# A change to a kernel

A Trainium2 kernel in raw Bass. Each change is traced through the code before it is run; then its result is given, and at the end why.

## The inputs

The reference program's inputs, by name, type and shape:

~~~text
x: float32 [6250, 256]
src: int32 [100000]
dst: int32 [100000]
L0_gnn_W: float32 [256, 256]
L0_gnn_att_src: float32 [8, 32]
L0_gnn_att_dst: float32 [8, 32]
L0_gnn_bias: float32 [256]
L0_mix_wq: float32 [256, 256]
L0_mix_bq: float32 [256]
L0_mix_wk: float32 [256, 256]
L0_mix_bk: float32 [256]
L0_mix_wv: float32 [256, 256]
L0_mix_bv: float32 [256]
L0_mix_wo: float32 [256, 256]
L0_mix_bo: float32 [256]
L0_ffn_Wr: float32 [256, 8]
L0_ffn_br: float32 [8]
L0_ffn_W1: float32 [8, 256, 512]
L0_ffn_b1: float32 [8, 512]
L0_ffn_W2: float32 [8, 512, 256]
L0_ffn_b2: float32 [8, 256]
L0_ffn_gamma: float32 [256]
L0_ffn_beta: float32 [256]
~~~

## The kernel

This version passes the check below. Parts that the changes do not touch are left out, as marked.

~~~python
from contextlib import ExitStack
import concourse.bass as bass
from concourse import mybir
F32 = mybir.dt.float32
I32 = mybir.dt.int32
BF16 = mybir.dt.bfloat16
ALU = mybir.AluOpType
ACT = mybir.ActivationFunctionType
AX_X = mybir.AxisListType.X
P = 128
N, D = 6250, 256
HEADS, FH = 8, 32
EDGES = 100000
EXPERTS, HIDDEN, TOPK = 8, 512, 2
LN_EPS = 1e-5
NORM_EPS = 1e-6
SLOPE = 0.2
# ... lines 18 to 24 stand in the diff
LAST = N - (NT - 1) * P
ROW = D + HEADS
C = D // P
HW = D + 2 * HEADS
QUAD = 4
# ... lines 30 to 42 left out
PAIRS = NT // 2
FJ = HIDDEN // P
EJ = TOPK * FJ
PAD_DST = NP - 1
assert STEPS == BODIES * BODY and NT % 16 == 1 and BODIES >= 2 * PAIRS + 4 and CL % 16 == 0
def gps_layer(nc, x, src, dst, gW, g_as, g_ad, g_bias, wq, bq, wk, bk, wv, bv, wo, bo, Wr, br, W1, b1, W2, b2,
              gamma, beta, out, table, src_pad, dst_pad, asrc_tab, smax_tab, xn_d, xa_d, dst_rows, spread):
    with ExitStack() as ctx:
        def sb(name, shape, dt=F32):
            return ctx.enter_context(nc.sbuf_tensor(name, shape, dt))
        def sem(name):
            return ctx.enter_context(nc.semaphore(name))
        bank = [ctx.enter_context(nc.psum_tensor(f"bank{i}", [P, 512], F32)) for i in range(8)]
        xT = sb("xT", [P, C * NP])
        xTv = xT[:].rearrange("p (c n) -> p c n", c=C)
        acc = sb("acc", [P, NT * ROW])
        accx = acc[:, 0:NT * D].rearrange("p (n f) -> p n f", f=D)
        accv = acc[:].rearrange("p (n f) -> p n f", f=ROW)
        aa = sb("aa", [P, NT * 24])
        aav = aa[:].rearrange("p (n k) -> p n k", k=24)
        mr = sb("mr", [P, NT * 2])
        mrv = mr[:].rearrange("p (n k) -> p n k", k=2)
        ident = sb("ident", [P, P])
        iota_f = sb("iota_f", [P, P])
        ones = sb("ones", [P, P])
        zeros = sb("zeros", [P, D])
        headmask = sb("headmask", [P, P])
        kbmask = sb("kbmask", [P, C, HEADS])
        wg = sb("wg", [P, C, HW])
        wqs, wks, wvs, wos = (sb(n, [P, C, D]) for n in ("wqs", "wks", "wvs", "wos"))
        bks, bvs, bos, gbs, bsum = (sb(n, [1, D]) for n in ("bks", "bvs", "bos", "gbs", "bsum"))
        brs = sb("brs", [1, EXPERTS])
        bqs = sb("bqs", [P, C])
        gam = sb("gam", [P, D])
        bet = sb("bet", [P, D])
        wrs = sb("wrs", [P, C, EXPERTS])
        brow_aa = sb("brow_aa", [1, SW], I32)
        brow_acc = sb("brow_acc", [1, SW], I32)
        dl = sb("dl", [P, SW])
        srci = sb("srci", [P, SW], I32)
        idx = sb("idx", [P, BODY], I32)
        kb = sb("kb", [P, C, HEADS])
        m_sb = sb("m_sb", [P, C, D])
# ... lines 86 to 93 stand in the diff
        at = [0]
        def area(size, parts=P, ints=False):
            a = at[0]
            at[0] += size
            assert at[0] <= WORK, at[0]
            return (worki if ints else work)[0:parts, a:a + size]
        ld_i, ld_f = area(WHOLE, 1, True), area(WHOLE, 1)
        before, stepk, moved = area(WHOLE, NB), area(SW, NB), area(SW, NB)
        kcol, bcol, tcol, tcol_i = area(SC), area(SC), area(SC), area(SC, ints=True)
# ... lines 103 to 105 left out
        rows_i = area(2 * SW, ints=True).rearrange("p (k c e) -> p k c e", k=2, c=SC)
# ... lines 107 to 109 left out
        mv = [area(16).rearrange("p (t k) -> p t k", k=2) for _ in range(2)]
        rstd = [area(8) for _ in range(2)]
        attb = area(2 * D).rearrange("p (k f) -> p k f", k=2)
        xs = [area(D) for _ in range(2)]
        xts = [area(D).rearrange("p (c n) -> p c n", c=C) for _ in range(2)]
# ... lines 115 to 117 left out
        sm = area(NT * HEADS).rearrange("p (n k) -> p n k", k=HEADS)
        at[0] = 0
        gath = area(BODY * ROW).rearrange("p (t f) -> p t f", f=ROW)
        oh = [area(QUAD * P).rearrange("p (t d) -> p t d", t=QUAD) for _ in range(4)]
        oht = [area(QUAD * P).rearrange("p (t e) -> p t e", t=QUAD) for _ in range(2)]
        away = [area(QUAD * P).rearrange("p (t d) -> p t d", t=QUAD) for _ in range(2)]
        dlr = area(BODY * P // 2).bitcast(BF16).rearrange("p (t e) -> p t e", t=BODY)
        et, el = area(QUAD * HEADS).rearrange("p (t k) -> p t k", t=QUAD), area(QUAD * HEADS).rearrange("p (t k) -> p t k", t=QUAD)
        eu = [area(QUAD * HEADS).rearrange("p (t k) -> p t k", t=QUAD) for _ in range(2)]
        ev = area(QUAD * HEADS).rearrange("p (t k) -> p t k", t=QUAD)
# ... lines 128 to 130 left out
        xr, xo = area(2 * D).rearrange("p (t f) -> p t f", f=D), area(2 * D).rearrange("p (t f) -> p t f", f=D)
        rq, rq2, rqx = area(16), area(16), area(2 * D)
        kvg, ksum = area(C * D).rearrange("p (m f) -> p m f", m=C), area(C)
        gT, kvm, ksr = area(C * D), area(C * P).rearrange("p (m f) -> p m f", m=C), area(D, 1)
        at[0] = 0
# ... lines 136 to 144 stand in the diff
        b2s = area(TOPK * D).rearrange("p (e f) -> p e f", e=TOPK)
        b2w = dl[:, 2 * D:3 * D]
        hT = area(EJ * 4 * P).rearrange("p (k n) -> p k n", k=EJ)
        zt, ot = ([area(D) for _ in range(2)] for _ in range(2))
        yb = [dl[:, D * k:D * k + D] for k in range(2)]
        st3, mv3 = area(6), area(2)
        const, ld, pads, padded, wts, w_att = (sem(n) for n in ("const", "ld", "pads", "padded", "weights", "w_att"))
        setup_dve, setup_pe, rows_got, watt = (sem(n) for n in ("setup_dve", "setup_pe", "rows_got", "watt"))
        x_in, x_rest = [sem(f"x_in{i}") for i in range(2)], sem("x_rest")
        rstd_made, rstd2_made, rstd3_made = (sem(n) for n in ("rstd_made", "rstd2_made", "rstd3_made"))
        stat, xs_made, xn_made, xs_turned, xts_out, xts_kept = (sem(n) for n in ("stat", "xs_made", "xn_made", "xs_turned", "xts_out", "xts_kept"))
        h_made, ht_out, aa_kept, xn_stored = (sem(n) for n in ("h_made", "ht_out", "aa_kept", "xn_stored"))
        stored = [sem(f"table_stored{i}") for i in range(2)]
        rows_turned, srci_made, shift_dve, shift_pe, sm_ready, shift_ready = (sem(n) for n in ("rows_turned", "srci_made", "shift_dve", "shift_pe", "sm_ready", "shift_ready"))
        gen_dve, gen_pe, gen_pool, gen_dma, gen_copy, gen_copy2, gen_got, gen_put, gen_scan, gen_done = (
            sem(n) for n in ("gen_dve", "gen_pe", "gen_pool", "gen_dma", "gen_copy", "gen_copy2", "gen_got", "gen_put",
                             "gen_scan", "gen_done"))
        acc_zero, seeded = sem("acc_zero"), sem("seeded")
        idx_staged, oh_made, oht_made, ad_made, eu_made, eu_pos, p_made, weighed, summed, added = (
            sem(n) for n in ("idx_staged", "oh_made", "oht_made", "ad_made", "eu_made", "eu_pos", "p_made",
                             "weighed", "summed", "added"))
        e_dve, away_made, dlr_used, ksum_added, dlb_made, dst_rows_out = (sem(n) for n in ("e_dve", "away_made", "dlr_used", "ksum_added", "dlb_made", "dst_rows_out"))
        dlr_in = [sem(f"dlr_in{j}") for j in range(4)]
        got = [sem(f"gathered{i}") for i in range(BODY)]
        xg_in, kx_out, k_made, k_out, phi_made, g_made = (sem(n) for n in ("xg_in", "kx_out", "k_made", "k_out", "phi_made", "g_made"))
        m_dve, m_pe = sem("m_dve"), sem("m_pe")
# ... lines 171 to 179 stand in the diff
        def field(a, ints=False):
            return (acc[:].bitcast(I32) if ints else acc[:])[0:CH, CL * a:CL * a + CL]
        score = acc[0:CH, 0:CL * HEADS].rearrange("p (j k) -> p j k", k=HEADS)
        f_step, f_dst, i_src, i_dst, i_to = field(8), field(9), field(10, True), field(11, True), field(12, True)
        gx = acc[0:CH, CL * 13:CL * 13 + 16 * HEADS].rearrange("p (j k) -> p j k", k=HEADS)
        gi = acc[:].bitcast(I32)[0:CH, CL * 13 + 128:CL * 13 + 144]
        ends = acc[0:CH, CL * 13 + 144:CL * 13 + 168].rearrange("p (a k) -> p a k", k=HEADS)
# ... lines 187 to 189 left out
        erow = acc[0:HEADS, CL * 13 + 184:CL * 13 + 184 + 3 * CH].rearrange("p (a c) -> p a c", a=3)
        crow = acc[0:HEADS, CL * 13 + 520:CL * 13 + 520 + 3 * CH].rearrange("p (a c) -> p a c", a=3)
        FAR = 65536.0
        def exact_maxima_pool(pool):
# ... lines 194 to 199 left out
            with nc.allow_non_contiguous_dma(reason="one number for each chunk"):
                pool.dma_start(i_next[0:CH - 1, :], dst_flat.rearrange("(p j) -> p j", j=CL)[1:CH, 0:1]).then_inc(gen_dma, 16)
            for t in (asrc_tab, smax_tab):
                pool.dma_start(t.rearrange("(n p) f -> p n f", p=P), aav[:, :, 0:HEADS]).then_inc(gen_dma, 16)
            pool.wait_ge(gen_dma, 80)
            pool.sem_inc(gen_pool, 1)
            with pool.Fori(0, CL // 16) as i:
                pool.tensor_copy(gi, i_src[:, bass.ds(16 * i, 16)]).then_inc(gen_copy, 1)
                pool.wait_ge(gen_copy, 2 * i + 1)
                settle(pool)
                for j in range(16):
                    pool.indirect_dma_start(out=gx[:, j, :], out_offset=None, in_=asrc_tab[:, :],
                                            in_offset=bass.IndirectOffsetOnAxis(ap=gi[:, j:j + 1], axis=0)).then_inc(gen_got, 16)
                pool.wait_ge(gen_got, 256 * i + 256)
                pool.tensor_copy(score[:, bass.ds(16 * i, 16), :], gx).then_inc(gen_copy, 1)
                pool.wait_ge(gen_copy, 2 * i + 2)
                settle(pool)
            pool.sem_inc(gen_pool, 1)
            pool.wait_ge(gen_done, 1)
            with pool.Fori(0, CL // 16) as i:
                pool.tensor_copy(gi, i_to[:, bass.ds(16 * i, 16)]).then_inc(gen_copy2, 1)
                pool.tensor_copy(gx, score[:, bass.ds(16 * i, 16), :]).then_inc(gen_copy2, 1)
                pool.wait_ge(gen_copy2, 2 * i + 2)
                settle(pool)
                for j in range(16):
                    pool.indirect_dma_start(out=smax_tab[:, :], out_offset=bass.IndirectOffsetOnAxis(ap=gi[:, j:j + 1], axis=0),
                                            in_=gx[:, j, :], in_offset=None, bounds_check=NP - 1, oob_is_err=False).then_inc(gen_put, 16)
# ... lines 227 to 230 left out
        def exact_maxima_pe(pe):
            pe.wait_ge(gen_dve, 6)
            for a in range(3):
                last = pe.matmul(bank[0][0:HEADS, a * CH:a * CH + CH], ends[:, a, :], ident[0:CH, 0:CH], start=True, stop=True)
            last.then_inc(gen_pe, 1)
            pe.wait_ge(gen_dve, 12)
            pe.matmul(bank[1][0:CH, 0:HEADS], crow[:, 2, :], ident[0:HEADS, 0:HEADS], start=True, stop=True).then_inc(gen_pe, 1)
        def exact_maxima_dve(dve, linker):
            then = linker(gen_dve)
# ... lines 240 to 244 left out
            then(dve.scalar_tensor_tensor(out=i_to, in0=f_step, scalar=FAR, in1=f_dst, op0=ALU.mult, op1=ALU.add))
# ... lines 246 to 248 left out
            then(dve.tensor_copy(ends[:, 1, :], f_dst[:, CL - 1:CL].broadcast_to([CH, HEADS])))
            dve.tensor_copy(ends[:, 2, :], f_dst[:, 0:1].broadcast_to([CH, HEADS]))
            then(dve.tensor_scalar(f_step, f_step, LOW, None, ALU.mult))
            for k in range(HEADS):
                last = dve.tensor_tensor_scan(score[:, :, k], f_step, score[:, :, k], LOW, ALU.add, ALU.max)
# ... lines 254 to 257 left out
            then(dve.tensor_copy(erow, bank[0][0:HEADS, 0:3 * CH].rearrange("p (a c) -> p a c", a=3)))
# ... lines 259 to 274 left out
        settled = sem("settled")
        def settle(eng):
            eng.sem_inc(settled, 1)
        def blocks_of(engine, starts, width, k, n):
            return nc.values_load_multi_w_load_instructions(
                starts[0:1, bass.ds(k, n)], engines=[engine], min_val=0, max_val=NB * width,
                skip_runtime_bounds_check_because="a block is the sum of NB comparisons, times width")[1]
        def rows_of(t, i, n=1):
            return t[bass.ds(i * P, n * P), :].rearrange("(n p) f -> p n f", p=P)
        @block.sync
        def _(sp):
            with nc.allow_non_contiguous_dma(reason="the last destination of each edge tile"):
# ... lines 287 to 289 left out
            for k, (a, b) in enumerate(((src, src_pad), (dst, dst_pad))):
# ... lines 291 to 299 left out
            with nc.allow_non_contiguous_dma(reason="256 numbers"):
                sp.dma_start(bqs[:], bq.rearrange("(c p) -> p c", p=P)).then_inc(wts, 16)
            for k, (t, w) in enumerate(((gam, gamma), (bet, beta))):
                sp.dma_start(t[:], w.rearrange("(a f) -> a f", a=1).broadcast_to([P, D])).then_inc(out_stored[k], 16)
            for k, w in enumerate((g_as, g_ad)):
                sp.dma_start(attb[:, k, :], w.rearrange("(a h) f -> a (h f)", a=1).broadcast_to([P, D])).then_inc(stored[k], 16)
            sp.dma_start(accx[:, 16:NT - 1, :], rows_of(x, 16, NT - 17)).then_inc(x_rest, 16)
            sp.wait_ge(const, CONSTS)
            sp.dma_start(accx[0:LAST, NT - 1, :], x[(NT - 1) * P:N, :]).then_inc(x_rest, 16)
            def store(u, h):
                g = 2 * u + h
                sp.wait_ge(ht_out, 8 * (g + 1) + 2)
                sp.dma_start(rows_of(table, 8 * g, 8), ht[:, 8 * h:8 * h + 8, 0:ROW]).then_inc(stored[h], 16)
                sp.wait_ge(xn_made, 8 * (g + 1))
                sp.dma_start(rows_of(xn_d, 8 * g, 8), accx[:, bass.ds(8 * g, 8), :]).then_inc(xn_stored, 16)
            with sp.Fori(0, 3) as u:
# ... lines 316 to 318 left out
            sp.dma_start(table[(NT - 1) * P:NP, :], ht[:, 0, 0:ROW]).then_inc(stored[0], 16)
# ... lines 320 to 330 left out
            def att(r, w=2):
# ... lines 332 to 342 left out
                sp.sem_inc(xo_free, 1)
            with sp.Fori(0, PAIRS) as r:
                kv(r)
            kv(PAIRS, 1)
            with sp.Fori(0, PAIRS) as r:
                att(r)
            att(PAIRS, 1)
            def p2(r, q, w=2):
                sp.wait_ge(x1_made, r + 1)
                if w == 2:
                    sp.dma_start(xa[q], rows_of(xa_d, 2 * r, 2)).then_inc(xa_in[q], 16)
                else:
                    sp.dma_start(xa[q][:, 0, :], xa_d[(NT - 1) * P:NP, :]).then_inc(xa_in[q], 16)
            with sp.Fori(0, PAIRS // 2) as u:
# ... lines 357 to 362 stand in the diff
                    sp.dma_start(out[bass.ds((2 * u + q) * P, P), :], ot[q]).then_inc(out_stored[q], 16)
            sp.wait_ge(out_made, NT + 2)
            sp.dma_start(out[(NT - 1) * P:N, :], ot[0][0:LAST, :]).then_inc(out_stored[0], 16)
            sp.wait_ge(out_stored[0], 16 * (PAIRS + 2))
            sp.wait_ge(out_stored[1], 16 * (PAIRS + 1))
        @block.gpsimd
        def _(pool):
            n = [0]
            def link(ins):
                n[0] += 1
                ins.then_inc(const, 1)
                pool.wait_ge(const, n[0])
            pool.memset(pad_i[:, 0, :], 0).then_inc(pads, 1)
            pool.memset(pad_i[:, 1, :], PAD_DST).then_inc(pads, 1)
            link(pool.memset(ones[:], 1.0))
            pool.memset(half[:], -0.5)
            link(pool.memset(zeros[:], 0.0))
            link(pool.memset(ident[:], 0.0))
            link(pool.affine_select(out=ident[:], in_=ident[:], compare_op=ALU.not_equal, fill=1.0, base=0,
                                    pattern=[[-1, P]], channel_multiplier=1))
            link(pool.iota(place[:], [[0, 1]], base=0, channel_multiplier=1, allow_small_or_imprecise_dtypes=True))
            link(pool.iota(bnum, [[0, 1]], base=1, channel_multiplier=1, allow_small_or_imprecise_dtypes=True))
            link(pool.iota(bthr, [[0, 1]], base=P, channel_multiplier=P, allow_small_or_imprecise_dtypes=True))
            link(pool.iota(stepk, [[1, SW]], base=0, channel_multiplier=0, allow_small_or_imprecise_dtypes=True))
            link(pool.iota(kcol, [[P, SC]], base=0, channel_multiplier=1, allow_small_or_imprecise_dtypes=True))
            link(pool.iota(iota_f[:], [[1, P]], base=0, channel_multiplier=0, allow_small_or_imprecise_dtypes=True))
            link(pool.memset(headmask[:], 0.0))
            for k in range(P // FH):
                last = pool.memset(headmask[FH * k:FH * k + FH, FH * k:FH * k + FH], 1.0)
            link(last)
            link(pool.memset(kbmask[:], 0.0))
# ... lines 394 to 404 stand in the diff
            def deviation(g, h, width=8):
                pool.wait_ge(stat, 3 * g + 3)
                pool.tensor_tensor(rstd[h][:, 0:width], mv[h][:, 0:width, 1], half[:, 0:width], ALU.pow).then_inc(rstd_made, 1)
            for k, t in enumerate((dst_pad, src_pad)):
                deviation(k, k)
# ... lines 410 to 412 left out
                for c in range(SC):
                    pool.indirect_dma_start(out=rows_i[:, 1 - k, c, :], out_offset=None, in_=t[:, :],
                                            in_offset=bass.IndirectOffsetOnAxis(ap=tcol_i[:, c:c + 1], axis=0)).then_inc(rows_got, 16)
            pool.wait_ge(wts, 16 * WEIGHTS)
            pool.tensor_add(bsum[:], bos[:], gbs[:]).then_inc(const, 1)
            def keep(i, j):
                pool.wait_ge(ht_out, i + 1 + 2)
                pool.tensor_copy(aav[:, bass.ds(i, 1), 0:16], ht[:, j:j + 1, D:HW]).then_inc(aa_kept, 1)
            pool.sem_inc(aa_kept, 16)
            with pool.Fori(0, 2) as u:
# ... lines 423 to 433 left out
            general = pool.value_load(flag[0:1, 0:1], min_val=0, max_val=1)
            with pool.If(general):
                exact_maxima_pool(pool)
            pool.sem_inc(sm_ready, 1)
            pool.wait_ge(stored[0], 16 * 5)
            pool.wait_ge(stored[1], 16 * 4)
            def gathers(i):
                for j in range(BODY):
                    if j % QUAD == 0:
                        pool.wait_ge(idx_staged, 4 * i + j // QUAD + 1)
                        pool.wait_ge(summed, BODY * i + j + QUAD)
                        settle(pool)
                    pool.indirect_dma_start(out=gath[:, j, :], out_offset=None, in_=table[:, :],
# ... lines 447 to 470 stand in the diff
                pool.wait_ge(yb_made, i + 1)
                pool.tensor_add(yb[q], yb[q], b2w).then_inc(yb_full, 1)
                pool.wait_ge(z_dve, 3 * i + 3)
                pool.tensor_tensor(mv3[:, 1:2], mv3[:, 1:2], half[:, 0:1], ALU.pow).then_inc(rstd3_made, 1)
# ... lines 475 to 480 left out
                pool.tensor_add(ot[q], zt[q], accv[:, bass.ds(i, 1), 0:D].rearrange("p a f -> p (a f)")).then_inc(out_made, 1)
            pool.wait_ge(w2_scaled, 1)
            pool.sem_inc(out_made, 2)
            with pool.Fori(0, PAIRS) as u:
# ... lines 485 to 488 left out
        def _(act):
            act.sem_inc(xts_out, 2)
            act.sem_inc(xts_kept, 2)
            act.sem_inc(ht_out, 2)
# ... lines 493 to 496 left out
            def keep_turned(i, q):
                act.copy(xTv[:, :, bass.ds(i * P, P)], bank[q][:, 0:D].rearrange("p (c n) -> p c n", c=C)).then_inc(xts_kept, 1)
# ... lines 499 to 504 left out
            with act.Fori(0, 3) as u:
# ... lines 506 to 518 left out
            def load_dlr(q, j):
                act.wait_ge(dlr_used, q + 1)
                act.dma_start(dlr[:, QUAD * (j % 4):QUAD * (j % 4) + QUAD, :],
                              dst_rows[bass.ds(QUAD * q, QUAD), :].rearrange("(a t) e -> a t e", a=1).broadcast_to([P, QUAD, P])).then_inc(dlr_in[j % 4], 16)
            def one_hot_far(q):
                act.wait_ge(oh_made, q + 1)
                for t in range(QUAD):
                    last = act.activation(away[1][:, t, :], iota_f[:], ACT.Abs, bias=dl[:, bass.ds(QUAD * q + t, 1)], scale=-1.0)
                last.then_inc(away_made, 1)
            def one_hots(q, j, u):
                act.wait_ge(dlr_in[j % 4], 16 * u + 16)
                act.wait_ge(oht_made, q + 1)
                act.activation(away[0], dlr[:, QUAD * (j % 4):QUAD * (j % 4) + QUAD, :], ACT.Abs, bias=place[:], scale=-1.0).then_inc(dlr_used, 1)
                act.wait_ge(away_made, q + 1)
                act.wait_ge(summed, QUAD * q + QUAD)
                act.activation(oh[j % 4], away[1], ACT.Relu, bias=ones[:, 0:1], scale=-1.0).then_inc(oh_made, 1)
                act.wait_ge(dlr_used, q + 1 + 4)
                act.wait_ge(ad_made, q + 1)
                act.activation(oht[j % 2], away[0], ACT.Relu, bias=ones[:, 0:1], scale=-1.0).then_inc(oht_made, 1)
            def p_of(q, j):
# ... lines 539 to 541 left out
                act.activation(gath[:, 4 * (j % 4):4 * (j % 4) + 4, D:ROW], ev, ACT.Exp, scale=-1.0).then_inc(p_made, 1)
            def stage(q, j):
                o = QUAD * (j % 4)
                act.copy(idx[:, o:o + QUAD], srci[:, bass.ds(QUAD * q + BODY, QUAD)]).then_inc(idx_staged, 1)
            def kv_h0(r, w=2):
                n = w * P
                act.wait_ge(k_made, r + 1)
                act.copy(kxs[:, :, 0:n], xTv[:, :, bass.ds(2 * P * r, n)]).then_inc(kx_out, 1)
# ... lines 550 to 554 left out
            def att_h0(r, w=2):
# ... lines 556 to 558 left out
                for m in range(C):
                    sl = slice(m * 2 * P, m * 2 * P + n)
                    act.activation(ea[:, sl], bank[5][:, sl], ACT.Exp, bias=bqs[:, m:m + 1])
                    last = act.activation(eb[:, sl], bank[5][:, sl], ACT.Relu, bias=bqs[:, m:m + 1])
                last.then_inc(q_out, 1)
            def att_h1(r, w=2):
                act.wait_ge(rq_made, r + 1)
                act.wait_ge(rq_spread, r + 1)
                act.copy(rqx[:, 0:w * D].rearrange("p (k f) -> p k f", f=FH),
                         rq[:, 0:w * HEADS].unsqueeze(2).broadcast_to([P, w * HEADS, FH])).then_inc(rqx_made, 1)
# ... lines 569 to 584 left out
            act.sem_inc(dlr_used, 4)
            act.sem_inc(oht_made, 1)
            act.sem_inc(oh_made, 1)
            act.sem_inc(k_out, 1)
            act.sem_inc(q_out, 1)
# ... lines 590 to 600 left out
            with act.Fori(1, PAIRS) as i:
# ... lines 602 to 605 left out
            with act.Fori(0, PAIRS) as r:
                body(A + r, {0: lambda: att_h0(r)}, {1: lambda: att_h1(r)})
            body(A + PAIRS, {0: lambda: att_h0(PAIRS, 1)}, {1: lambda: att_h1(PAIRS, 1)}, left=1)
            body(BODIES - 1, {}, {}, left=0)
            def y_evac(r, q, w=2):
# ... lines 611 to 625 stand in the diff
                    act.activation(hT[:, k, 0:w * P], bank[k % 4][:, 0:w * P], ACT.Gelu, bias=b1s[:, k:k + 1]).then_inc(hid_out, 1)
            act.sem_inc(hid_out, 4)
            with act.Fori(0, NT // 4) as g:
                hidden(g)
            hidden(NT // 4, 1)
        @block.tensor
        def _(pe):
            pe.wait_ge(const, CONSTS)
# ... lines 634 to 644 left out
            pe.sem_inc(xs_turned, 2)
            pe.sem_inc(h_made, 2)
# ... lines 647 to 660 left out
            with pe.Fori(0, 3) as u:
# ... lines 662 to 680 left out
            general = pe.value_load(flag[0:1, 0:1], min_val=0, max_val=1)
# ... lines 682 to 684 left out
            pe.sem_inc(summed, BODY)
            pe.sem_inc(ad_made, 2)
            pe.matmul(bank[6][:], zeros[:, 0:P], zeros[:].unsqueeze(1).broadcast_to([P, C, D]), start=True, stop=False)
            for t in (k_made, g_made, rq_spread, att_made):
                pe.sem_inc(t, 1)
            def spread_ad(q, j, b):
                pe.wait_ge(oht_made, q + 1 + 1)
                if not (isinstance(q, int) and q < 2):
                    pe.wait_ge(eu_made, q - 1)
                for t in range(QUAD):
                    o = AD_AT + 16 * t
                    last = pe.matmul(bank[2 if j % 2 == 0 else 7][:, o:o + 16], oht[j % 2][:, t, :], aa[:, 8:][:, bass.ds(b[t], 16)], start=True, stop=True)
                last.then_inc(ad_made, 1)
            def sum_up(q, j):
                pe.wait_ge(oh_made, q + 1 + 1)
                pe.wait_ge(weighed, q + 1)
                for t in range(QUAD):
                    pe.wait_ge(added, QUAD * q + t + 1)
                    pe.matmul(bank[SUMS[t]][:, 0:ROW], oh[j % 4][:, t, :], gath[:, 4 * (j % 4) + t, :], start=True, stop=True).then_inc(summed, 1)
# ... lines 704 to 747 left out
            def att_h0(r, w=2):
                n = w * P
                pe.wait_ge(q_out, r + 1)
                if not (isinstance(r, int) and r == 0):
                    pe.wait_ge(xo_made, r)
                for m in range(C):
                    for c in range(C):
                        last = pe.matmul(bank[5][:, m * 2 * P:m * 2 * P + n], wqs[:, c, m * P:m * P + P], xTv[:, c, bass.ds(2 * P * r, n)],
# ... lines 756 to 798 left out
            with pe.Fori(1, PAIRS) as i:
# ... lines 800 to 806 left out
            with pe.Fori(1, PAIRS - 1) as r:
                body(A + r, att(r))
            body(A + PAIRS - 1, att(PAIRS - 1, 2, 1))
            body(A + PAIRS, {**att(PAIRS, 1), 3: lambda: None})
            body(BODIES - 1, {1: lambda: att_h3(PAIRS, PAIRS + 1, 1)}, last=True)
            pe.wait_ge(added, STEPS + 4)
# ... lines 813 to 819 stand in the diff
                        last = pe.transpose(bank[q][:, c * D + t * P:c * D + t * P + P], ys[q][:, t, c * P:c * P + P], ident[:])
                last.then_inc(y_turned, 1)
                k = P if w == 2 else LAST
                for t in range(w):
                    last = pe.matmul(bank[2][0:1, 0:D], ones[0:k, 0:1], ys[q][0:k, t, :], start=False, stop=(w == 1))
                last.then_inc(y_used, 1)
            with pe.Fori(0, PAIRS // 2) as u:
# ... lines 827 to 829 left out
            pe.wait_ge(route_dve, 1)
            for c in range(C):
                last = pe.matmul(bank[3][:, c:c + 1], mrow[0:1, c * P:c * P + P], ones[0:1, 0:1], start=True, stop=True)
            last.then_inc(route_pe, 1)
            pe.wait_ge(route_dve, 2)
# ... lines 835 to 844 stand in the diff
                for k in range(EJ):
                    e, j = k // FJ, k % FJ
                    pe.wait_ge(hid_out, EJ * g + k + 1)
                    for c in range(C):
# ... lines 849 to 854 stand in the diff
                        if t == 0:
                            pe.wait_ge(hid_out, EJ * g + k + 5)
                        last = pe.matmul(bank[4 + t % 2][:, 0:D], hT[:, k, t * P:t * P + P], w2s[:, k, :], start=(k == 0), stop=(k == EJ - 1))
                    last.then_inc(moe_made, 1)
            with pe.Fori(0, NT // 4) as g:
# ... lines 860 to 862 left out
        def _(dve):
            def linker(s, n=0):
                count = [n]
                def then(ins):
                    count[0] = count[0] + 1
                    ins.then_inc(s, 1)
                    dve.wait_ge(s, count[0])
                return then
            def tile_of(i):
                return accx[:, bass.ds(i, 1), :].rearrange("p a f -> p (a f)")
            def statistics(g, h, width=8):
                then = linker(stat, 3 * g)
                settle(dve)
                for j in range(width):
                    last = dve.bn_stats(stats[:, j, :], tile_of(8 * g + j))
# ... lines 878 to 882 left out
                dve.tensor_scalar(mv[h][:, 0:width, 1], mv[h][:, 0:width, 1], LN_EPS, None, ALU.add).then_inc(stat, 1)
            def normalize(g, h, width=8):
                dve.wait_ge(rstd_made, g + 1)
                for j in range(width):
                    xj = tile_of(8 * g + j)
                    mean, rs = mv[h][:, j, 0:1], rstd[h][:, j:j + 1]
                    dve.wait_ge(xs_turned, 8 * g + j + 1)
                    dve.tensor_scalar(xs[j % 2], xj, mean, rs, ALU.subtract, ALU.mult).then_inc(xs_made, 1)
                    dve.tensor_scalar(xj, xj, mean, rs, ALU.subtract, ALU.mult).then_inc(xn_made, 1)
            then = linker(setup_dve)
# ... lines 893 to 897 left out
            dve.wait_ge(const, CONSTS)
# ... lines 899 to 903 left out
            then(dve.tensor_reduce(cnt, before, AX_X, ALU.add))
# ... lines 905 to 907 left out
            for k in range(2):
                for t, width in ((brow_aa, 24), (brow_acc, ROW)):
                    dve.tensor_scalar(t[0:1, k * SW // 2:(k + 1) * SW // 2], bank[2 + k][0:1, 0:SW // 2], float(width), None, ALU.mult)
            then(dve.tensor_copy(bcol, bank[4][:, 0:SC]))
            dve.tensor_scalar(b128, bcol, float(P), None, ALU.mult)
            then(dve.scalar_tensor_tensor(out=tcol, in0=bcol, scalar=-1.0, in1=kcol, op0=ALU.mult, op1=ALU.add))
            then(dve.tensor_scalar(tcol_i, tcol, float(ET - 1), None, ALU.min))
            dve.wait_ge(wts, 16 * WEIGHTS)
            for k in range(2):
                dve.wait_ge(stored[k], 16)
                last = dve.tensor_mul(prod[:, k, :, :], wg[:, :, 0:D], attb[:, k:k + 1, :].broadcast_to([P, C, D]))
            last.then_inc(watt, 1)
            dve.wait_ge(watt, 1)
            for k in range(2):
                for c in range(C):
                    last = dve.tensor_reduce(wg[:, c, D + HEADS * k:D + HEADS * k + HEADS], prod[:, k, c, :].rearrange("p (h f) -> p h f", f=FH), AX_X, ALU.add)
            last.then_inc(watt, 1)
            dve.wait_ge(x_rest, 32)
            with dve.Fori(0, 2) as u:
                for h in range(2):
                    normalize(2 * u + h, h)
                    statistics(2 * u + 2 + h, h)
            normalize(4, 0)
            statistics(6, 0, 1)
            normalize(5, 1)
            normalize(6, 0, 1)
# ... lines 934 to 966 left out
            dve.scalar_tensor_tensor(out=aav[:, :, 16:24], in0=sm, scalar=SLOPE, in1=sm, op0=ALU.mult, op1=ALU.max).then_inc(shift_ready, 1)
# ... lines 968 to 970 left out
            dve.sem_inc(added, 4)
            dve.sem_inc(ksum_added, 2)
            for t in (phi_made, phiq_made, qn_made, xo_made, xo_free):
                dve.sem_inc(t, 1)
            def weigh(q, j):
# ... lines 976 to 978 left out
                dve.tensor_mul(h, h, g[:, :, D:ROW].unsqueeze(3).broadcast_to([P, QUAD, HEADS, FH])).then_inc(weighed, 1)
            def score_and_add(score_q, js, u, add_q, b):
                def add(t):
                    if add_q is not None:
# ... lines 983 to 986 left out
                        dve.tensor_add(sums, sums, bank[SUMS[t]][:, 0:ROW]).then_inc(added, 1)
# ... lines 988 to 995 left out
                dve.tensor_add(et, gath[:, 4 * (js % 4):4 * (js % 4) + 4, D:ROW], ad[:, :, 0:8]).then_inc(e_dve, 1)
                add(0)
                dve.wait_ge(e_dve, 2 * score_q + 1)
                dve.scalar_tensor_tensor(out=el, in0=et, scalar=SLOPE, in1=et, op0=ALU.mult, op1=ALU.max).then_inc(e_dve, 1)
# ... lines 1000 to 1002 left out
                add(2)
                add(3)
            def halves(t, n):
                return t[:, 0:2 * D].rearrange("p (m n) -> p m n", m=2)[:, :, 0:n]
            def kv_h1(r, w=2):
                dve.wait_ge(k_out, r + 2)
                dve.wait_ge(g_made, r + 1)
                dve.scalar_tensor_tensor(out=ph[:, 0:w * D], in0=ea[:, 0:w * D], scalar=1.0, in1=eb[:, 0:w * D],
                                         op0=ALU.min, op1=ALU.add).then_inc(phi_made, 1)
# ... lines 1012 to 1015 left out
            def m_stage():
                then = linker(m_dve)
# ... lines 1018 to 1020 left out
                for m in range(C):
                    dve.tensor_scalar(kb[:, m, :], kbmask[:, m, :], ksum[:, m:m + 1], None, ALU.mult)
# ... lines 1023 to 1026 left out
                then(dve.tensor_mul(kvm, bank[5][:, 0:D].rearrange("p (m f) -> p m f", m=C), headmask[:].unsqueeze(1).broadcast_to([P, C, P])))
                dve.wait_ge(m_pe, 3)
                then(dve.tensor_copy(m_sb[:], bank[6][:].rearrange("p (m f) -> p m f", m=C)))
            def att_h1(r, w=2):
# ... lines 1031 to 1033 left out
                dve.scalar_tensor_tensor(out=halves(ph, n), in0=halves(ea, n), scalar=1.0, in1=halves(eb, n),
                                         op0=ALU.min, op1=ALU.add).then_inc(phiq_made, 1)
            def att_h2(r, w=2):
                dve.wait_ge(norm_made, r + 1)
                then = linker(norm_dve, r)
                then(dve.tensor_scalar(rq2[:, 0:8 * w], bank[5][:, 0:8 * w], NORM_EPS, None, ALU.add))
# ... lines 1040 to 1050 left out
            def body(i, hooks, last=False):
                b = blocks_of(mybir.EngineType.DVE, brow_acc, ROW, BODY * i, BODY)
# ... lines 1053 to 1064 left out
            with dve.Fori(1, PAIRS) as i:
# ... lines 1066 to 1075 left out
            with dve.Fori(1, PAIRS) as r:
                body(A + r, att(r))
            body(A + PAIRS, att(PAIRS, 1))
            body(BODIES - 1, {2: lambda: att_h4(PAIRS, 1)}, last=True)
            dve.wait_ge(added, STEPS + 4)
            then = linker(den_done)
# ... lines 1082 to 1123 stand in the diff
                dve.wait_ge(route_act, k)
                then(dve.tensor_reduce(rt[:, a:a + 1], ex, AX_X, ALU.add))
                then(dve.reciprocal(rt[:, a + 1:a + 2], rt[:, a:a + 1]))
                then(dve.tensor_scalar(out_, ex, rt[:, a + 1:a + 2], None, ALU.mult))
            def first_greatest(v, top, where, then):
                then(dve.tensor_reduce(top, v, AX_X, ALU.max))
                then(dve.tensor_scalar(rt[:, 72:80], v, top, 100.0, ALU.is_lt, ALU.mult))
                then(dve.tensor_add(rt[:, 80:88], rt[:, 72:80], iota_f[0:1, 0:8]))
                then(dve.tensor_reduce(where, rt[:, 80:88], AX_X, ALU.min))
            then = linker(route_dve)
            dve.wait_ge(y_used, PAIRS + 1 + 2)
            then(dve.tensor_scalar(mrow, bank[2][0:1, 0:D], 1.0 / N, None, ALU.mult))
            dve.wait_ge(route_pe, 1)
            then(dve.tensor_copy(mcol, bank[3][:, 0:C]))
            dve.wait_ge(route_pe, 2)
            then(dve.tensor_add(rt[:, 0:8], bank[3][0:1, 16:24], brs[:]))
            softmax(rt[:, 0:8], rt[:, 16:24], 1, rt[:, 26:34], 24, then)
            then(dve.tensor_scalar(rt[:, 64:72], rt[:, 26:34], float(N), 1e-30, ALU.mult, ALU.max))
            then(dve.reciprocal(rt[:, 72:80], rt[:, 64:72]))
            then(dve.tensor_scalar(rt[:, 80:88], rt[:, 72:80], CAPACITY, 1.0, ALU.mult, ALU.min))
            then(dve.tensor_mul(rt[:, 96:104], rt[:, 26:34], rt[:, 80:88]))
            softmax(rt[:, 96:104], rt[:, 40:48], 2, rt[:, 56:64], 48, then)
            first_greatest(rt[:, 56:64], rt[:, 88:89], sel[:, 2:3], then)
# ... lines 1147 to 1152 stand in the diff
            then(dve.reciprocal(sel[:, 0:1], rt[:, 91:92]))
# ... lines 1154 to 1164 stand in the diff
            then(dve.tensor_scalar(b2w, b2s[:, 0, :], selb[:, 0:1], None, ALU.mult))
            dve.scalar_tensor_tensor(out=b2w, in0=b2s[:, 1, :], scalar=selb[:, 1:2], in1=b2w, op0=ALU.mult, op1=ALU.add).then_inc(w2_scaled, 1)
            dve.sem_inc(z_made, 2)
            def finish(i, q):
                x1 = accv[:, bass.ds(i, 1), 0:D].rearrange("p a f -> p (a f)")
                dve.tensor_scalar(yb[q], x1, mr[:, bass.ds(2 * i, 1)], mr[:, bass.ds(2 * i + 1, 1)], ALU.subtract, ALU.mult).then_inc(yb_made, 1)
# ... lines 1171 to 1175 left out
                then = linker(z_dve, 3 * i)
                settle(dve)
                then(dve.bn_stats(st3, zt[q]))
                settle(dve)
                then(dve.bn_aggr(mv3, st3))
                dve.tensor_scalar(mv3[:, 1:2], mv3[:, 1:2], LN_EPS, None, ALU.add).then_inc(z_dve, 1)
                dve.wait_ge(rstd3_made, i + 1)
                dve.tensor_scalar(zt[q], zt[q], mv3[:, 0:1], mv3[:, 1:2], ALU.subtract, ALU.mult).then_inc(zn_made, 1)
            with dve.Fori(0, PAIRS) as u:
# ... lines 1185 to 1190 left out
_SCRATCH = [("table", (NP, ROW), F32), ("src_pad", (ET, P), I32), ("dst_pad", (ET, P), I32), ("asrc_tab", (NP, HEADS), F32),
            ("smax_tab", (NP, HEADS), F32), ("xn_d", (NP, D), F32), ("xa_d", (NP, D), F32), ("dst_rows", (SW, P), BF16)]
# ... lines 1193 to 1209 left out
~~~

## The check

Each version is built for the chip and then run in the instruction-level simulator with its race detector on. The run must end, and the outputs must be finite and agree with the reference within bounds. A version can fail by a data race, a semaphore race, a deadlock, NaN or inf, wrong values, a read of memory that it has not written, or a refusal by the build. The simulator fills memory that was never written with NaN and refuses most reads of bytes that still belong to an earlier tile.

## Change 1, to the kernel above

~~~diff
--- before.py
+++ after.py
@@ -18,7 +18,7 @@
 CAPACITY = float(-(-N * 5 // (4 * EXPERTS)))
 SPREAD = 60.0
 LOW = -1.0e38
-CONSTS, WEIGHTS, ROUTE = 16, 12, 33
+CONSTS, WEIGHTS, ROUTE = 15, 12, 32
 EXPS = (5, 14, 28)
 NT = -(-N // P)
 NP = NT * P
@@ -86,8 +86,6 @@
         half = sb("half", [P, 8])
         place = sb("place", [P, 1])
         flag = sb("flag", [1, 1], I32)
-        mult7 = sb("mult7", [P, 7])
-        pidx7 = sb("pidx7", [P, 7])
         WORK = 17072
         work = sb("work", [P, WORK])
         worki = work[:].bitcast(I32)
@@ -136,9 +134,10 @@
         ys = [area(2 * D).rearrange("p (t f) -> p t f", f=D) for _ in range(2)]
         xa = [area(2 * D).rearrange("p (t f) -> p t f", f=D) for _ in range(2)]
         st2 = area(12).rearrange("p (t k) -> p t k", k=6)
+        ab2 = [area(4).rearrange("p (t k) -> p t k", k=2) for _ in range(2)]
         mv2 = [area(4).rearrange("p (t k) -> p t k", k=2) for _ in range(2)]
         mrow, mcol, rt, sel, selb = area(D, 1), area(C), area(128, 1), area(4, 1), area(4)
-        eidx = area(7 * TOPK, ints=True).rearrange("p (e k) -> p e k", k=7)
+        sel_i = area(TOPK, 1, ints=True)
         w1s = area(TOPK * C * HIDDEN).rearrange("p (e c f) -> p e c f", e=TOPK, c=C)
         w2s = area(EJ * D).rearrange("p (k f) -> p k f", f=D)
         b1s = area(EJ)
@@ -171,9 +170,10 @@
         xr_in, q_made, q_out, phiq_made, norm_made, norm_dve, rq_made, rqx_made, rq_spread, qn_made, att_made, xo_made, xo_stored, xo_free = (
             sem(n) for n in ("xr_in", "q_made", "q_out", "phiq_made", "norm_made", "norm_dve", "rq_made", "rqx_made",
                              "rq_spread", "qn_made", "att_made", "xo_made", "xo_stored", "xo_free"))
-        den_done, x1_dve, x1_made, y_made, y_turned, y_out, y_used = (sem(n) for n in ("den_done", "x1_dve", "x1_made", "y_made", "y_turned", "y_out", "y_used"))
+        den_done, x1_dve, x1_scaled, ab_made, x1_made, y_made, y_turned, y_out, y_used = (sem(n) for n in ("den_done", "x1_dve", "x1_scaled", "ab_made", "x1_made", "y_made", "y_turned", "y_out", "y_used"))
         xa_in = [sem(f"xa_in{i}") for i in range(2)]
-        route_dve, route_pe, route_act, w_picked, w2_scaled = (sem(n) for n in ("route_dve", "route_pe", "route_act", "w_picked", "w2_scaled"))
+        route_dve, route_pe, route_act, picked, w1_in, w2_in, w2_scaled = (
+            sem(n) for n in ("route_dve", "route_pe", "route_act", "picked", "w1_in", "w2_in", "w2_scaled"))
         hid_made, hid_out, moe_made, yb_made, yb_full, z_made, z_dve, zn_made, zg_made, out_made = (
             sem(n) for n in ("hid_made", "hid_out", "moe_made", "yb_made", "yb_full", "z_made", "z_dve", "zn_made", "zg_made", "out_made"))
         out_stored = [sem(f"out_stored{i}") for i in range(2)]
@@ -357,6 +357,15 @@
                 for q in range(2):
                     p2(2 * u + q, q)
             p2(PAIRS, 0, 1)
+            sp.wait_ge(picked, 1)
+            sp.wait_ge(y_out, PAIRS + 3)
+            for e in range(TOPK):
+                pick = bass.ds(sp.value_load(sel_i[0:1, e:e + 1], min_val=0, max_val=EXPERTS - 1), 1)
+                sp.dma_start(w1s[:, e, :, :], W1[pick, :, :].rearrange("a (c p) f -> p (a c) f", p=P)).then_inc(w1_in, 16)
+                with nc.allow_non_contiguous_dma(reason="512 numbers"):
+                    sp.dma_start(b1s[:, e * FJ:(e + 1) * FJ], b1[pick, :].rearrange("a (j p) -> p (a j)", p=P)).then_inc(w1_in, 16)
+                sp.dma_start(w2s[:, e * FJ:(e + 1) * FJ, :], W2[pick, :, :].rearrange("a (j p) f -> p (a j) f", p=P)).then_inc(w2_in, 16)
+                sp.dma_start(b2s[:, e, :], b2[pick, :].broadcast_to([P, D])).then_inc(w2_in, 16)
             with sp.Fori(0, PAIRS) as u:
                 for q in range(2):
                     sp.wait_ge(out_made, 2 * u + q + 1 + 2)
@@ -394,11 +403,6 @@
             for c in range(C):
                 for k in range(P // FH):
                     last = pool.memset(kbmask[FH * k:FH * k + FH, c, 4 * c + k:4 * c + k + 1], 1.0)
-            link(last)
-            for k, rows in enumerate((D, D, HIDDEN, HIDDEN, HIDDEN, HIDDEN, 1)):
-                off = (0, P, 0, P, 2 * P, 3 * P, 0)[k]
-                last = pool.memset(mult7[:, k:k + 1], float(rows))
-                pool.iota(pidx7[:, k:k + 1], [[0, 1]], base=off, channel_multiplier=1 if k < 6 else 0, allow_small_or_imprecise_dtypes=True)
             link(last)
             link(pool.memset(accx[:, NT - 1, :], 0.0))
             assert n[0] == CONSTS, n[0]
@@ -447,24 +451,25 @@
                                             in_offset=bass.IndirectOffsetOnAxis(ap=idx[:, j:j + 1], axis=0)).then_inc(got[j], 16)
             with pool.Fori(0, BODIES) as i:
                 gathers(i)
+            pool.sem_inc(x1_made, 2)
+            def add_xa(r, q, u, w=2):
+                t1 = accv[:, bass.ds(2 * r, w), 0:D]
+                pool.wait_ge(x1_scaled, r + 1)
+                pool.wait_ge(xa_in[q], 16 * u + 16)
+                pool.tensor_add(t1, t1, xa[q][:, 0:w, :]).then_inc(x1_made, 1)
             def deviation2(r, q, w=2):
-                pool.wait_ge(x1_dve, 4 * r + 4)
+                pool.wait_ge(x1_dve, 3 * r + 3)
                 pool.tensor_tensor(mv2[q][:, 0:w, 1], mv2[q][:, 0:w, 1], half[:, 0:w], ALU.pow).then_inc(rstd2_made, 1)
-            with pool.Fori(0, PAIRS // 2) as u:
+            add_xa(0, 0, 0)
+            add_xa(1, 1, 0)
+            deviation2(0, 0)
+            with pool.Fori(0, PAIRS // 2 - 1) as u:
                 for q in range(2):
-                    deviation2(2 * u + q, q)
+                    add_xa(2 * u + q + 2, q, u + 1)
+                    deviation2(2 * u + q + 1, 1 - q)
+            add_xa(PAIRS, 0, PAIRS // 2, 1)
+            deviation2(PAIRS - 1, 1)
             deviation2(PAIRS, 0, 1)
-            pool.wait_ge(route_dve, ROUTE)
-            for e in range(TOPK):
-                def pick(out_, tab, k):
-                    pool.indirect_dma_start(out=out_, out_offset=None, in_=tab,
-                                            in_offset=bass.IndirectOffsetOnAxis(ap=eidx[:, e, k:k + 1], axis=0)).then_inc(w_picked, 16)
-                for c in range(C):
-                    pick(w1s[:, e, c, :], W1.rearrange("e d f -> (e d) f"), c)
-                for j in range(FJ):
-                    pick(w2s[:, e * FJ + j, :], W2.rearrange("e f d -> (e f) d"), 2 + j)
-                    pick(b1s[:, e * FJ + j:e * FJ + j + 1], b1.rearrange("e (f a) -> (e f) a", a=1), 2 + j)
-                pick(b2s[:, e, :], b2[:, :], 6)
             pool.wait_ge(out_stored[0], 16)
             pool.wait_ge(out_stored[1], 16)
             def tail(i, q, u):
@@ -611,15 +616,29 @@
                 act.wait_ge(y_turned, r + 1)
                 act.copy(xTv[:, :, bass.ds(2 * P * r, w * P)],
                          bank[q][:].rearrange("p (c n) -> p c n", c=C)[:, :, 0:w * P]).then_inc(y_out, 1)
+            def normalize(r, q, w=2):
+                act.wait_ge(ab_made, 3 * r + 3 + 3)
+                act.wait_ge(y_used, r + 1)
+                for t in range(w):
+                    x1 = accv[:, bass.ds(2 * r + t, 1), 0:D].rearrange("p a f -> p (a f)")
+                    last = act.activation(ys[q][:, t, :], x1, ACT.Identity, bias=ab2[q][:, t, 1:2], scale=ab2[q][:, t, 0:1])
+                last.then_inc(y_made, 1)
             act.sem_inc(y_out, 2)
-            with act.Fori(0, PAIRS // 2) as u:
+            act.sem_inc(y_made, 2)
+            normalize(0, 0)
+            with act.Fori(0, PAIRS // 2 - 1) as u:
                 for q in range(2):
+                    normalize(2 * u + q + 1, 1 - q)
                     y_evac(2 * u + q, q)
+            normalize(PAIRS - 1, 1)
+            y_evac(PAIRS - 2, 0)
+            normalize(PAIRS, 0, 1)
+            y_evac(PAIRS - 1, 1)
             y_evac(PAIRS, 0, 1)
             for k, sl in enumerate((slice(16, 24), slice(40, 48), slice(90, 91))):
                 act.wait_ge(route_dve, EXPS[k])
                 act.activation(rt[:, sl], rt[:, sl], ACT.Exp).then_inc(route_act, 1)
-            act.wait_ge(w_picked, 16 * TOPK * (C + 2 * FJ + 1))
+            act.wait_ge(w1_in, 16 * 2 * TOPK)
             def hidden(g, w=4):
                 for k in range(EJ):
                     act.wait_ge(hid_made, EJ * g + k + 1)
@@ -813,7 +832,7 @@
             pe.matmul(bank[2][0:1, 0:D], zeros[:, 0:1], zeros[:, 0:D], start=True, stop=False)
             pe.sem_inc(y_used, 2)
             def turn_y(r, q, w=2):
-                pe.wait_ge(y_made, r + 1)
+                pe.wait_ge(y_made, r + 1 + 2)
                 pe.wait_ge(y_out, r + 1)
                 for c in range(C):
                     for t in range(w):
@@ -835,10 +854,10 @@
             for c in range(C):
                 last = pe.matmul(bank[3][0:1, 16:16 + EXPERTS], mcol[:, c:c + 1], wrs[:, c, :], start=(c == 0), stop=(c == C - 1))
             last.then_inc(route_pe, 1)
-            pe.wait_ge(route_dve, ROUTE - 2)
+            pe.wait_ge(route_dve, ROUTE - 1)
             pe.matmul(bank[3][:, 32:36], ones[0:1, :], sel, start=True, stop=True).then_inc(route_pe, 1)
-            pe.wait_ge(w_picked, 16 * TOPK * (C + 2 * FJ + 1))
-            pe.wait_ge(w2_scaled, 1)
+            pe.wait_ge(route_dve, ROUTE)
+            pe.wait_ge(w1_in, 16 * 2 * TOPK)
             pe.wait_ge(y_out, PAIRS + 3)
             def experts(g, w=4):
                 n = w * P
@@ -849,6 +868,7 @@
                         last = pe.matmul(bank[k % 4][:, 0:n], w1s[:, e, c, j * P:j * P + P], xTv[:, c, bass.ds(4 * P * g, n)],
                                          start=(c == 0), stop=(c == C - 1))
                     last.then_inc(hid_made, 1)
+                pe.wait_ge(w2_scaled, 1)
                 for t in range(w):
                     pe.wait_ge(z_made, 4 * g + t + 1)
                     for k in range(EJ):
@@ -1082,42 +1102,46 @@
             den = accv[:, :, D:ROW]
             then(dve.tensor_scalar(den, den, 1e-30, None, ALU.max))
             then(dve.reciprocal(den, den))
-            dve.sem_inc(x1_made, 2)
-            def x1_of(r, q, u, w=2):
-                then = linker(x1_dve, 4 * r)
+            def scale(r, w=2):
                 t1 = accv[:, bass.ds(2 * r, w), :]
                 h = t1[:, :, 0:D].rearrange("p t (k f) -> p t k f", f=FH)
-                then(dve.tensor_mul(h, h, t1[:, :, D:ROW].unsqueeze(3).broadcast_to([P, w, HEADS, FH])))
-                dve.wait_ge(xa_in[q], 16 * u + 16)
-                dve.tensor_add(t1[:, :, 0:D], t1[:, :, 0:D], xa[q][:, 0:w, :]).then_inc(x1_made, 1)
+                dve.tensor_mul(h, h, t1[:, :, D:ROW].unsqueeze(3).broadcast_to([P, w, HEADS, FH])).then_inc(x1_scaled, 1)
+            def statistics2(r, q, w=2):
+                then = linker(x1_dve, 3 * r)
                 dve.wait_ge(x1_made, r + 1 + 2)
                 settle(dve)
                 for t in range(w):
-                    last = dve.bn_stats(st2[:, t, :], t1[:, t, 0:D])
+                    last = dve.bn_stats(st2[:, t, :], accv[:, bass.ds(2 * r + t, 1), 0:D].rearrange("p a f -> p (a f)"))
                 then(last)
+                if not (isinstance(r, int) and r == 0):
+                    dve.wait_ge(ab_made, 3 * r)
                 settle(dve)
                 for t in range(w):
                     last = dve.bn_aggr(mv2[q][:, t, :], st2[:, t, :])
                 then(last)
                 dve.tensor_scalar(mv2[q][:, 0:w, 1], mv2[q][:, 0:w, 1], LN_EPS, None, ALU.add).then_inc(x1_dve, 1)
-            def y_of(r, q, w=2):
-                t1 = accv[:, bass.ds(2 * r, w), :]
+            def factors(r, q, w=2):
                 dve.wait_ge(rstd2_made, r + 1)
-                dve.tensor_copy(mrv[:, bass.ds(2 * r, w), :], mv2[q][:, 0:w, :])
-                dve.wait_ge(y_used, r + 1)
-                for t in range(w):
-                    last = dve.tensor_scalar(ys[q][:, t, :], t1[:, t, 0:D], mv2[q][:, t, 0:1], mv2[q][:, t, 1:2], ALU.subtract, ALU.mult)
-                last.then_inc(y_made, 1)
-            def round_(u, w=2):
-                x1_of(2 * u + 1, 1, u)
-                y_of(2 * u, 0)
-                x1_of(2 * u + 2, 0, u + 1, w)
-                y_of(2 * u + 1, 1)
-            x1_of(0, 0, 0)
+                dve.wait_ge(y_made, r + 1)
+                dve.tensor_copy(mrv[:, bass.ds(2 * r, w), :], mv2[q][:, 0:w, :]).then_inc(ab_made, 1)
+                dve.tensor_copy(ab2[q][:, 0:w, 0], mv2[q][:, 0:w, 1]).then_inc(ab_made, 1)
+                dve.scalar_tensor_tensor(out=ab2[q][:, 0:w, 1], in0=mv2[q][:, 0:w, 0], scalar=-1.0, in1=mv2[q][:, 0:w, 1],
+                                         op0=ALU.mult, op1=ALU.mult).then_inc(ab_made, 1)
+            dve.sem_inc(ab_made, 3)
+            scale(0)
+            scale(1)
+            statistics2(0, 0)
             with dve.Fori(0, PAIRS // 2 - 1) as u:
-                round_(u)
-            round_(PAIRS // 2 - 1, 1)
-            y_of(PAIRS, 0, 1)
+                for q in range(2):
+                    scale(2 * u + q + 2)
+                    statistics2(2 * u + q + 1, 1 - q)
+                    factors(2 * u + q, q)
+            scale(PAIRS, 1)
+            statistics2(PAIRS - 1, 1)
+            factors(PAIRS - 2, 0)
+            statistics2(PAIRS, 0, 1)
+            factors(PAIRS - 1, 1)
+            factors(PAIRS, 0, 1)
             def softmax(src_, ex, k, out_, a, then):
                 then(dve.tensor_reduce(rt[:, a:a + 1], src_, AX_X, ALU.max))
                 then(dve.tensor_scalar(ex, src_, rt[:, a:a + 1], None, ALU.subtract))
@@ -1147,6 +1171,7 @@
             then(dve.tensor_scalar(rt[:, 104:112], iota_f[0:1, 0:8], sel[:, 2:3], -4.0, ALU.is_equal, ALU.mult))
             then(dve.tensor_add(rt[:, 112:120], rt[:, 56:64], rt[:, 104:112]))
             first_greatest(rt[:, 112:120], rt[:, 89:90], sel[:, 3:4], then)
+            dve.tensor_copy(sel_i, sel[:, 2:4]).then_inc(picked, 1)
             then(dve.tensor_sub(rt[:, 90:91], rt[:, 89:90], rt[:, 88:89]))
             dve.wait_ge(route_act, 3)
             then(dve.tensor_scalar(rt[:, 91:92], rt[:, 90:91], 1.0, None, ALU.add))
@@ -1154,11 +1179,7 @@
             then(dve.tensor_mul(sel[:, 1:2], rt[:, 90:91], sel[:, 0:1]))
             dve.wait_ge(route_pe, 3)
             then(dve.tensor_copy(selb, bank[3][:, 32:36]))
-            for e in range(TOPK):
-                last = dve.scalar_tensor_tensor(out=eidx[:, e, :], in0=mult7[:], scalar=selb[:, 2 + e:3 + e], in1=pidx7[:], op0=ALU.mult, op1=ALU.add)
-            then(last)
-            dve.wait_ge(route_dve, ROUTE)
-            dve.wait_ge(w_picked, 16 * TOPK * (C + 2 * FJ + 1))
+            dve.wait_ge(w2_in, 16 * 2 * TOPK)
             for e in range(TOPK):
                 w2e = w2s[:, e * FJ:(e + 1) * FJ, :]
                 dve.tensor_scalar(w2e, w2e, selb[:, e:e + 1], None, ALU.mult)
~~~

### Trace

1. Hunks in order.
- `CONSTS` becomes 15 and `ROUTE` 32. `mult7` and `pidx7` go.
- In `work`, `ab2` (8 words) and `sel_i` (2 words) come and `eidx` (14 words) goes.
- Semaphores `x1_scaled`, `ab_made`, `picked`, `w1_in`, `w2_in` are new, and `w_picked` goes.
- SP loads expert weights by register index.
- Pool loses one `link` and its gathers, gains `add_xa`, and now raises `x1_made` by 2.
- ACT gains `normalize`, which writes `ys`.
- PE offsets `y_made` by 2, waits on `ROUTE`, and moves its `w2_scaled` wait.
- DVE splits into `scale`, `statistics2` and `factors`, writes `sel_i`, and waits on `w2_in`.

2. Does `assert n[0] == CONSTS` hold? The links are: ones, zeros, ident, affine (4); place, bnum, bthr, stepk, kcol, iota_f (10); headmask twice (12); kbmask twice (14); accx (15). One `link(last)` survives after the kbmask loop. The total is 15, and `n[0]` matches.

3. `route_dve` counts: mrow, mcol and logits reach 3. The first softmax reaches 8, with its exp at 5. Four more reach 12. The second softmax reaches 17, with its exp at 14. The first greatest reaches 21, two more 23, and the second greatest 27. The sub is 28, the add 29, the reciprocal 30, `sel[:,1:2]` 31 and selb 32. `EXPS` (5, 14, 28) fits. The PE matmul on `sel` waits 31, so all of `sel` is written. The later b2w `then` becomes 33 and waits on 33. `dve.tensor_copy(sel_i, ...)` is outside the count and raises only `picked`.

4. Space: 8 + 2 - 14 = -4 words, so the layout shrinks. `sel_i` has one partition and two int32 values, written from exact small floats. It is allocated under that name and written before `picked`.

5. Pair loops: NT=49, PAIRS=24, loop u=0..10, so k=2u+q runs 0..21.
- DVE: scale 0, 1; stat 0; then scale(k+2), stat(k+1), factors(k), reaching scale 23, stat 22, factors 21. The tail is scale 24, stat 23, factors 22, stat 24, factors 23, factors 24. Complete.
- Pool: add 0, 1; dev 0; then add(k+2), dev(k+1), reaching add 23, dev 22. The tail is add 24, dev 23, dev 24. Complete.
- ACT: normalize 0; then normalize(k+1), evac(k). The tail is normalize 23, evac 22, normalize 24, evac 23, evac 24. Complete.

6. Can these block each other? stat(k+1) needs add(k+1), which pool issues before dev(k). add(k+1) needs scale(k+1), issued a trip earlier, and the load for k+1, whose SP wait is `x1_made` k+2 = 2 + k, met by add(k-1). factors(k) needs dev(k), which needs stat(k). It also needs `y_made` k+1 = 2+(k-1), that is normalize(k-2), which needs factors(k-2). normalize(k+1) needs `y_used` k+2, that is turn_y(k-1), whose `y_out` k is evac(k-3), already issued. Every arrow points backwards; there is no cycle.

7. Reuse of small buffers.
- `mv2[q]`: stat(r) writes after `ab_made` 3r = 3+3(r-1), so factors(r-2) is complete. At r=1 the value 3 is the initial credit, and slot 1 is fresh. At r=24 the wait is 72, reached by factors(22).
- `ab2[q]`: `dve.wait_ge(y_made, r + 1)` places normalize(r-2) before the overwrite. ACT reads at 3r+6, so all three writes have finished.
- `ys[q]`: `y_used` r+1 means the column sums of r-2 are finished, and the transposes precede them on PE.
- `st2`: the `then` on bn_aggr is waited before the next bn_stats. `x1_dve` counts three per pair, matching pool's 3r+3.

8. Accumulator rows: scale(r) raises `x1_scaled`, pool adds in place after r+1, and DVE reads after `x1_made` r+3, which is the add itself. ACT's read follows `ab_made`. Pool operands are all in SBUF. `xa_in[q]` waits: pair 2 has 32 on q=0, and pair 24 has 16*12+16=208, its 13th load. Each wait asks for the full count of loads issued.

9. The riskier move: `pool.sem_inc(x1_made, 2)` now follows issue of the last gathers, not DVE's den phase. The first loads write `xa`, words 1024..2047, aliasing `gath` slots 3..7 (264 words each; slot 7 ends at 2112). Could SP overwrite live rows? At that moment pool knows only that earlier bodies are summed, so the semaphore alone does not protect. But SP runs `att(PAIRS, 1)` before `p2(0, 0)`. It stores the last xo, made by DVE's `{2: lambda: att_h4(PAIRS, 1)}` in body BODIES-1. SP's wait lines inside `att` are left out. DVE's body loads blocks `BODY * i, BODY`, so its adds in body i are of that body's quads. By hook 2 the adds of quads 0 and 1, slots 0..7, are issued, each needing its `summed`. Pool's DMA into those slots, ACT's exps, DVE's weighing and PE's reads all precede those sums. So xa lies wholly inside finished slots, as far as the printed lines show.

10. ys at words 0..1023 and `mv2`/`ab2` above 2048: written only after DVE's `added` STEPS+4 and the den steps, or by ACT after `ab_made`. No live row remains.

11. SP weight loads: `picked` comes after `y_used`, the route steps and the second greatest, hence after every engine's edge and attention work. `w1s` views: `a (c p) f -> p (a c) f` gives [128, 2, 512], with expert stride 131072 = 2*65536, so it merges. b1 gives [128, 4] with strides 512 and 4*128. W2 gives [128, 4, 256]. b2 is [1, 256] broadcast. Feature j*128+p lands in column e*FJ+j, as `b1s[:, k:k + 1]` expects. Per expert there are two `w1_in` and two `w2_in` increments; 64 is the full sum for each, and the Trainium skill (DMA: Bandwidth & Descriptors) says only the full count shows landed data.

12. PE starts experts after `ROUTE`: the selb read of bank 3 is done, the mrow read of bank 2 is earlier, and banks 0 and 1 are freed by `y_out` 27. The moved `w2_scaled` wait stands before the first use of `w2s`. The hidden matmuls need only w1s and xT. ACT writes hT after `w1_in`, and PE uses of hT in block g-1 precede `hid_made` of block g. `b2w` on pool keeps its `w2_scaled` wait.

13. Values: `ab2` holds rs and -mean*rs, so Identity gives x*rs - mean*rs, the former result up to rounding. The scale and bias are [P,1] fp32 operands; the ScalarE page of the Trainium skill allows per-partition pointer operands there. `mrv` is still written, and DVE's later `y_used` wait covers it before `finish`.

14. Weighing: all counts close, and no cycle or missing writer was found. The riskiest access is SP's first load into `xa` over `gath`. It is closed by DVE's hook-2 `att_h4(PAIRS, 1)` behind the adds of quads 0 and 1, with some reliance on SP's unseen wait. The forecast is a pass.

Verdict before the run: it passes the check (chance of passing: 82 in 100).

### Result

The version passed the check.

## Why change 1 passed

A near version failed with a data race:

~~~text
PsumBankConflict: PSUM bank conflict (core 0): PE WRITE(bank3) and the earlier DVE READ(bank3) both use PSUM bank 3, partitions 0-31, and nothing orders them: the earlier instruction is DVE instruction #2354 and engine PE is only synchronized with DVE instructions through #2353.
Prior Instruction I-7907 : DVE TensorCopy wait:S[route_pe]>=3 out=[dt.float32@work_set+2466:[[17072, 128], [1, 4]]] in=[dt.float32@bank3_set+32:[[512, 128], [1, 4]]]  update:S[route_dve]++1
[cut]
~~~

From that version to this one:

~~~diff
--- before.py
+++ after.py
@@ -618,5 +618,5 @@
                          bank[q][:].rearrange("p (c n) -> p c n", c=C)[:, :, 0:w * P]).then_inc(y_out, 1)
             def normalize(r, q, w=2):
-                act.wait_ge(ab_made, 3 * r + 3)
+                act.wait_ge(ab_made, 3 * r + 3 + 3)
                 act.wait_ge(y_used, r + 1)
                 for t in range(w):
@@ -857,4 +857,5 @@
             pe.wait_ge(route_dve, ROUTE - 1)
             pe.matmul(bank[3][:, 32:36], ones[0:1, :], sel, start=True, stop=True).then_inc(route_pe, 1)
+            pe.wait_ge(route_dve, ROUTE)
             pe.wait_ge(w1_in, 16 * 2 * TOPK)
             pe.wait_ge(y_out, PAIRS + 3)
@@ -1113,6 +1114,6 @@
                     last = dve.bn_stats(st2[:, t, :], accv[:, bass.ds(2 * r + t, 1), 0:D].rearrange("p a f -> p (a f)"))
                 then(last)
-                if not (isinstance(r, int) and r < 2):
-                    dve.wait_ge(ab_made, 3 * r - 3)
+                if not (isinstance(r, int) and r == 0):
+                    dve.wait_ge(ab_made, 3 * r)
                 settle(dve)
                 for t in range(w):
@@ -1127,4 +1128,5 @@
                 dve.scalar_tensor_tensor(out=ab2[q][:, 0:w, 1], in0=mv2[q][:, 0:w, 0], scalar=-1.0, in1=mv2[q][:, 0:w, 1],
                                          op0=ALU.mult, op1=ALU.mult).then_inc(ab_made, 1)
+            dve.sem_inc(ab_made, 3)
             scale(0)
             scale(1)
~~~

The easiest place to break was PSUM bank 3. PE fills `bank[3][:, 32:36]` from `sel`, and DVE reads it in `then(dve.tensor_copy(selb, bank[3][:, 32:36]))`, raising `route_dve` to 32. The expert matmuls then write `bank[k % 4]`, which is bank 3 again at k=3.

PE's earlier wait, `ROUTE - 1` = 31, covers only `sel`. The `w1_in` wait does not help: SP issues those loads after `picked`, which DVE raises before it reads bank 3. `y_out` comes from ACT. `w2_scaled` is later on DVE, but its wait stands after the hidden matmuls of the group. So only `pe.wait_ge(route_dve, ROUTE)` orders the read before the write.

The near version lacks that line. Its message names the DVE TensorCopy from `bank3_set+32`, #2354, with PE synchronized only through #2353, likely the multiply that brought `route_dve` to 31. The PE instruction is not named in the printed part; it is likely the k=3 hidden matmul.

The `ab_made` edits shift waits and credit by 3 together and leave their thresholds equivalent.

The rule comes from the message. The PSUM page agrees that two engines on one bank and quadrant collide, even at other columns, and reports an error status on trn2. The near version on a chip: not run.

The trace in hindsight. The forecast was right. Step 12 decided it: experts start after `ROUTE`, so "the selb read of bank 3 is done"; step 3 supplies the count of 32. Step 12 did not say that `w1_in` alone would be too weak. Step 9 rested on left-out lines: SP's waits inside `att`, and which adds DVE has issued by hook 2. The pass reports no race on the `xa` load over `gath` in the simulated run, but does not show that the reasoning given there is the real protection. It also bears out the `ab_made` and `y_made` credits of steps 6 and 7: no deadlock and no race was reported.

To carry over. When a change replaces a late wait by one raised earlier (here `w_picked` by `w1_in`, started from `picked`), check each PSUM bank the waiting engine writes next for another engine's read that the old wait covered.
